# A change to a kernel

A Trainium2 kernel in raw Bass. Each change is traced through the code before it is run; then its result is given, and at the end why.

## The inputs

The reference program's inputs, by name, type and shape:

~~~text
x: float32 [2, 1024, 256]
ctx_1024: float32 [2, 77, 256]
L0_attn_ln_w: float32 [256]
L0_attn_ln_b: float32 [256]
L0_attn_in_proj_w: float32 [1160, 256]
L0_attn_conv_w: float32 [640, 1, 4]
L0_attn_conv_b: float32 [640]
L0_attn_dt_bias: float32 [8]
L0_attn_A_log: float32 [8]
L0_attn_D_skip: float32 [8]
L0_attn_norm_w: float32 [512]
L0_attn_out_proj_w: float32 [256, 512]
L0_ffn_gate_w: float32 [64, 256]
L0_ffn_gate_b: float32 [64]
L0_ffn_w1: float32 [64, 176, 256]
L0_ffn_w2: float32 [64, 256, 176]
L0_ffn_w3: float32 [64, 176, 256]
L0_ffn_ws1: float32 [352, 256]
L0_ffn_ws2: float32 [256, 352]
L0_ffn_ws3: float32 [352, 256]
~~~

## The kernel

This version passes the check below. Parts that the changes do not touch are left out, as marked.

~~~python
from contextlib import ExitStack
import numpy as np
import concourse.bass as bass
from concourse import mybir
F32 = mybir.dt.float32
I32 = mybir.dt.int32
U32 = mybir.dt.uint32
BF16 = mybir.dt.bfloat16
ALU = mybir.AluOpType
ACT = mybir.ActivationFunctionType
AX = mybir.AxisListType
P = 128
TOKENS, D = 2048, 256
SEQ = 1024
KD = D // P
TILES = 4
GROUP = TILES * P
GROUPS = TOKENS // GROUP
INNER, STATE, HEADS, HEAD = 512, 64, 8, 64
CONV_DIM, TAPS = INNER + 2 * STATE, 4
CB = CONV_DIM // P
PROJ = 2 * INNER + 2 * STATE + HEADS
CTX = 77
EXPERTS, TOP, CAP, FF = 64, 6, 128, 176
# ... lines 25 to 27 left out
RING, BUF = 8, 4
FIRST, DEEP = TOP, 6
# ... lines 30 to 32 left out
LAST = GROUPS - 1
# ... lines 34 to 39 left out
C_ID, C_LE, C_LT, C_ONE, C_IOTA, C_TOK, C_CARRY, C_PART, C_KEY = 0, 128, 256, 384, 512, 576, 592, 596, 600
C_ALL = C_KEY + EXPERTS
KEY = 2 * EXPERTS * CAP
def constants():
# ... lines 44 to 49 left out
    c[:, C_IOTA:C_IOTA + EXPERTS] = np.arange(EXPERTS)[None, :]
    c[:, C_TOK:C_TOK + TOKENS // P] = i[:, None] + P * np.arange(TOKENS // P)[None, :]
    c[:, C_CARRY:C_CARRY + GROUPS] = (np.arange(GROUPS) * GROUP % SEQ != 0)[None, :]
# ... lines 53 to 62 stand in the diff
    def of(self, g, k=None):
        return (g * self.per + (self.per if k is None else k)) * self.unit
# ... lines 65 to 76 stand in the diff
    TH = TILES * HEADS
    FILLS = 2 * TILES + 2 * TILES + 1
    LIST = FIRST + EXPERTS + RING
    FULL_GROUPS = 2
    SAFE = FULL_GROUPS * GROUP
    with ExitStack() as ctx:
        def sb(name, shape, dt=F32):
            return ctx.enter_context(nc.sbuf_tensor(name, shape, dt))
        def signal(name, per, unit=1, ahead=0):
            return Signal(nc, ctx, name, per, unit, ahead)
        bank = [ctx.enter_context(nc.psum_tensor(f"bank{i}", [P, 512], F32)) for i in range(8)]
        A, B, C, DD = bank[0:2], bank[2:4], bank[4:6], bank[6:8]
        cs = sb("cs", [P, C_ALL])
        ident, le, lt, ones = (cs[:, c:c + P] for c in (C_ID, C_LE, C_LT, C_ONE))
# ... lines 91 to 97 stand in the diff
        conv_b_s = sb("conv_b_s", [P, CB])
        rows8_s = sb("rows8_s", [P, 3, HEADS])
        neg_a = sb("neg_a", [P, HEADS])
        norm_w_s = sb("norm_w_s", [P, INNER // P])
        w_out_s = sb("w_out_s", [P, INNER // P, D])
        gate_s = sb("gate_s", [P, KD, EXPERTS])
# ... lines 104 to 125 left out
        a_s = sb("a_s", [P, TILES, HEADS])
# ... lines 127 to 129 left out
        cum = sb("cum", [P, TILES, HEADS])
        to_end = sb("to_end", [P, TILES, HEADS])
# ... lines 132 to 140 stand in the diff
        state = sb("state", [2 * STATE, TILES + 1, WIDE])
# ... lines 142 to 163 left out
        counts = sb("counts", [P, TILES + 1, EXPERTS], BF16)
# ... lines 165 to 170 left out
        e_num = sb("e_num", [EXPERTS, 6])
        e_hot = sb("e_hot", [EXPERTS, EXPERTS])
        f_hot = sb("f_hot", [EXPERTS, FIRST])
        e_blank = sb("e_blank", [1, RING])
        e_list_i = sb("e_list_i", [1, LIST + 1], I32)
# ... lines 176 to 193 left out
        yo = over(zs, 0, [P, RING, D])
        def up_weights(q, k, n):
            lo = k * W_UP + n * P
            return w_ring[q][:, lo:lo + (P if n < 2 else W_UP - 2 * P)]
# ... lines 198 to 204 stand in the diff
        s_second = signal("s_second", TILES, 16)
# ... lines 206 to 221 left out
        s_z = signal("s_z", TILES)
# ... lines 223 to 236 left out
        s_xs = signal("s_xs", TILES)
        s_btok = signal("s_btok", 1)
# ... lines 239 to 250 stand in the diff
        m_y = signal("m_y", TILES)
# ... lines 252 to 255 left out
        s_yoff = signal("s_yoff", TILES * HEADS)
# ... lines 257 to 285 left out
        s_elg = signal("s_elg", TILES)
# ... lines 287 to 293 left out
        m_rank = signal("m_rank", TILES)
        s_fits = signal("s_fits", 2 * TILES)
# ... lines 296 to 306 left out
        m_cnt = signal("m_cnt", 3)
        s_elist = signal("s_elist", 5)
# ... lines 309 to 332 left out
        def half_bank(banks, t):
            return banks[t // 2][:, t % 2 * D:(t % 2 + 1) * D]
        def score(t):
            return C[t // 2][:, t % 2 * P:t % 2 * P + CTX]
# ... lines 337 to 343 stand in the diff
            for g in range(LAST):
                scan(g)
                tail_and_front(g, g + 1)
            finale(LAST)
        def turned(g, t):
            return (DD if g == LAST and t < 2 else B)[t % 2]
# ... lines 350 to 353 left out
        def pair_end(t):
            return t // 2 * 2 + 2
# ... lines 356 to 362 left out
            def of(self, sig, back=0):
                n = self.j + 1 - back
                return n * sig.per * sig.unit if self.turn is None else (self.turn * RING + n) * (sig.per * sig.unit)
# ... lines 366 to 392 left out
        def number_of(engine, at, top, least=0):
            return engine.value_load(e_list_i[0:1, at], min_val=least, max_val=top)
        @block.sync
        def _(sp):
# ... lines 397 to 403 left out
            sp.dma_start(cs[:], cst).then_inc(s_const.sem, 16)
# ... lines 405 to 411 stand in the diff
            sp.dma_start(ws3_s[:], ws3).then_inc(s_shared.sem, 16)
            for n, (lo, hi) in enumerate(SB):
                sp.dma_start(ws2_s[0:hi - lo, n, :], ws2[lo:hi, :]).then_inc(s_shared.sem, 16)
            def fill_rows(lo, hi):
                sp.dma_start(rows_dram[lo * CAP:hi * CAP].rearrange("(n p) w -> p n w", p=P),
                             blank[:].unsqueeze(1).to_broadcast([P, hi - lo, ROW])).then_inc(s_table.sem, 16)
            def fill_sum(lo, hi):
                sp.dma_start(acc[lo * P:hi * P].rearrange("(n p) d -> p n d", p=P),
                             blank[:, 0:D].unsqueeze(1).to_broadcast([P, hi - lo, D])).then_inc(s_second.sem, 16)
            def move_c(g):
                sp.wait_ge(s_conv.sem, s_conv.of(g))
                if g:
                    sp.wait_ge(m_g.sem, m_g.of(g - 1))
# ... lines 425 to 430 stand in the diff
            def scan(g):
                if g:
# ... lines 433 to 435 left out
                sp.dma_start(ctx_s[:], ctx_in[g]).then_inc(ctx_loaded.sem, 16)
                sp.dma_start(ctx_t_s[:], ctx_t[g]).then_inc(ctx_loaded.sem, 16)
                if g:
# ... lines 439 to 452 stand in the diff
                if g == 0:
# ... lines 454 to 460 left out
                if g == 1:
# ... lines 462 to 468 stand in the diff
            def entry(at):
# ... lines 470 to 477 left out
            sp.wait_ge(m_y.sem, m_y.of(LAST))
            for q in range(FIRST):
                load_expert(q, full[q])
            sp.wait_ge(t_yg.sem, t_yg.of(LAST))
# ... lines 482 to 529 left out
        def _(pool):
# ... lines 531 to 621 left out
            def add_early(step):
                rows, index, b = yo[:, step.slot(), :], tab_s[:, step.slot(), :], step.odd()
# ... lines 624 to 671 left out
            def add_rows(step):
                rows, index, b = yo[:, step.slot(-1), :], tab_s[:, step.slot(-1), :], step.odd(-1)
# ... lines 674 to 695 left out
        def _(act):
            act.wait_ge(s_early.sem, s_early.of(0))
            act.activation(neg_a[:], rows8_s[:, 1, :], ACT.Exp).then_inc(s_exp_a.sem, 1)
            def channels(g):
                for t in range(TILES):
# ... lines 701 to 703 left out
                    for k in range(KD):
                        ins = act.activation(xnt[:, k, t * P:(t + 1) * P], DD[t % 2][:, k * P:(k + 1) * P],
# ... lines 706 to 711 left out
            def raw_x(g, c):
# ... lines 713 to 715 left out
                if g and c == 0:
                    act.wait_ge(m_y.sem, m_y.of(g - 1))
# ... lines 718 to 720 left out
                act.activation(conv[:, c, :], DD[c % 2][:], ACT.Identity,
# ... lines 722 to 724 left out
                act.activation(conv[:, c, :], conv[:, c, :], ACT.Silu).then_inc(s_conv.sem, 1)
# ... lines 726 to 737 stand in the diff
                act.activation(b_tok[:].rearrange("p t n -> p (t n)"), C[0][:, 0:TILES * STATE], ACT.Copy).then_inc(s_btok.sem, 1)
            def front(g):
# ... lines 740 to 744 left out
                conv_act(g, 1)
# ... lines 746 to 752 stand in the diff
                act.activation(e_cum[:].rearrange(flat), cum[:].rearrange(flat), ACT.Exp).then_inc(s_ecum.sem, 1)
                act.activation(e_end[:].rearrange(flat), to_end[:].rearrange(flat), ACT.Exp).then_inc(s_ecum.sem, 1)
                for half in range(2):
                    side = slice(half * STATE, (half + 1) * STATE)
# ... lines 757 to 767 stand in the diff
                        act.wait_ge(s_drop.sem, s_drop.of(g, 2 * t + half + 1))
                        pair = m_s[:, t, half * (HEADS // 2):(half + 1) * (HEADS // 2), :]
                        act.activation(pair, pair, ACT.Exp, scale=-1.0).then_inc(s_decay.sem, 1)
# ... lines 771 to 823 left out
            def tail_and_front(g, f):
# ... lines 825 to 836 left out
                conv_act(f, 2)
# ... lines 838 to 846 stand in the diff
                if step.needs(4 - ahead):
                    act.wait_ge(m_h.sem, step.of(m_h, 4 - ahead))
                act.activation(xb_t[:, step.buf(ahead)].rearrange("p k c -> p (k c)"), turned_rows(step, ahead)[:, 0:D],
# ... lines 850 to 898 left out
        def _(dve):
# ... lines 900 to 959 left out
            def dt_after(g):
                dve.wait_ge(s_u.sem, s_u.of(g))
                dve.tensor_scalar(dt_den[:], dt_u[:], 2.0, None, ALU.add).then_inc(s_sq.sem, 1)
                dve.wait_ge(s_sq.sem, s_sq.of(g, 1))
                dve.reciprocal(dt_den[:], dt_den[:]).then_inc(s_sq.sem, 1)
                dve.wait_ge(s_sq.sem, s_sq.of(g, 2))
                dve.tensor_tensor(dt_s[:], dt_u[:], dt_den[:], ALU.mult).then_inc(s_sq.sem, 1)
                dve.wait_ge(s_sq.sem, s_sq.of(g, 3))
                dve.tensor_tensor(dt_q[:], dt_s[:], dt_s[:], ALU.mult).then_inc(s_sq.sem, 1)
                dve.wait_ge(s_sq.sem, s_sq.of(g))
                dve.tensor_scalar(dt_p[:], dt_q[:], ATANH[0], None, ALU.mult).then_inc(s_poly.sem, 1)
                for n, c in enumerate(ATANH[1:]):
                    dve.wait_ge(s_poly.sem, s_poly.of(g, n + 1))
                    dve.scalar_tensor_tensor(out=dt_p[:], in0=dt_p[:], scalar=c, in1=dt_q[:],
                                             op0=ALU.add, op1=ALU.mult).then_inc(s_poly.sem, 1)
                dve.wait_ge(s_poly.sem, s_poly.of(g, len(ATANH)))
                dve.scalar_tensor_tensor(out=dt_p[:], in0=dt_p[:], scalar=1.0, in1=dt_s[:],
                                         op0=ALU.add, op1=ALU.mult).then_inc(s_poly.sem, 1)
                dve.wait_ge(s_poly.sem, s_poly.of(g))
                dve.wait_ge(s_dtv.sem, s_dtv.of(g))
                dve.scalar_tensor_tensor(out=dt[:].rearrange(flat), in0=dt_p[:], scalar=2.0,
                                         in1=dt_relu[:], op0=ALU.mult, op1=ALU.add).then_inc(s_dt.sem, 1)
                dve.wait_ge(s_dt.sem, s_dt.of(g, 1))
                if g == 0:
                    dve.wait_ge(s_wout.sem, s_wout.of(0))
                dve.tensor_tensor(a_s[:], dt[:], neg_a[:].unsqueeze(1).to_broadcast([P, TILES, HEADS]),
                                  ALU.mult).then_inc(s_dt.sem, 1)
# ... lines 987 to 993 left out
            def front(g):
# ... lines 995 to 999 left out
                dve.wait_ge(s_weights.sem, s_weights.of(0))
# ... lines 1001 to 1005 left out
                dve.tensor_copy(lt_b[:], lt).then_inc(s_small.sem, 1)
                dve.tensor_copy(ones_b[:], ones).then_inc(s_small.sem, 1)
# ... lines 1008 to 1010 left out
                first_apply(1)
# ... lines 1012 to 1039 stand in the diff
                if g * GROUP % SEQ == 0:
                    dve.memset(state[:, 0, :], 0.0).then_inc(s_state.sem, 1)
# ... lines 1042 to 1044 left out
                dve.tensor_tensor(gm[:], C[0][:].rearrange("p (t l) -> p t l", t=TILES),
                                  le.unsqueeze(1).to_broadcast([P, TILES, P]), ALU.mult).then_inc(s_gm.sem, 1)
                dve.wait_ge(s_gm.sem, s_gm.of(g))
                inputs(g)
            def masked_decay(g, t):
                dve.wait_ge(s_decay.sem, s_decay.of(g, 2 * t + 2))
                dve.tensor_tensor(m_s[:, t], m_s[:, t],
                                  gm[:, t, :].unsqueeze(1).to_broadcast([P, HEADS, P]), ALU.mult).then_inc(s_m.sem, 1)
# ... lines 1053 to 1143 left out
            def choose(g, tiles=ALL):
# ... lines 1145 to 1167 left out
                if tiles[0] == 0:
                    if g:
                        dve.wait_ge(s_counts.sem, s_counts.of(g - 1))
                    dve.tensor_copy(counts[:, 0, :], counts[:, TILES, :]).then_inc(s_counts.sem, 1)
                for t in tiles:
                    dve.wait_ge(s_chosen.sem, s_chosen.of(g, t + 1))
                    dve.wait_ge(s_counts.sem, s_counts.of(g, t + 1))
                    dve.tensor_tensor(counts[:, t + 1, :], counts[:, t, :], chosen[:, t, :], ALU.add).then_inc(s_counts.sem, 1)
            def shared_mult(g, n):
# ... lines 1177 to 1179 left out
                dve.tensor_tensor(hs[0:hi - lo, n, :], shared_banks(g, n)[1][0:hi - lo, :], hs[0:hi - lo, n, :],
# ... lines 1181 to 1188 stand in the diff
                                             in1=cs[:, C_KEY:C_KEY + EXPERTS], op0=ALU.mult, op1=ALU.add).then_inc(s_fits.sem, 1)
                for t in tiles:
                    dve.wait_ge(s_fits.sem, s_fits.of(g, 2 * t + 2))
# ... lines 1192 to 1195 left out
                for t in tiles:
                    dve.wait_ge(s_order.sem, s_order.of(g, t + 1))
                    dve.tensor_scalar(slot_i[:, g % 2, t, :], top_key[:, t, :], -1.0, float(KEY), ALU.mult, ALU.add).then_inc(s_slot.sem, 1)
# ... lines 1199 to 1205 left out
            active, e_rank = e_num[:, 1:2], e_num[:, 2:3]
            is_full, f_rank, is_early = e_num[:, 3:4], e_num[:, 4:5], e_num[:, 5:6]
            def full_flags():
                dve.wait_ge(m_full.sem, m_full.of(0, 1))
                dve.tensor_scalar(is_full, C[1][0:EXPERTS, 0:1], float(CAP), None, ALU.is_ge).then_inc(s_full.sem, 1)
            def full_order():
                dve.wait_ge(m_full.sem, m_full.of(0, 2))
                dve.tensor_copy(f_rank, C[1][0:EXPERTS, 1:2]).then_inc(s_full.sem, 1)
                dve.wait_ge(s_full.sem, s_full.of(0, 2))
                dve.tensor_scalar(is_early, f_rank, float(FIRST), is_full, ALU.is_lt, ALU.mult).then_inc(s_full.sem, 1)
                dve.tensor_scalar(f_hot[:], cs[0:EXPERTS, C_IOTA:C_IOTA + FIRST], f_rank, is_full,
                                  ALU.is_equal, ALU.mult).then_inc(s_full.sem, 1)
            def full_list():
                dve.wait_ge(m_full.sem, m_full.of(0, 3))
                dve.tensor_scalar(e_list_i[:, 0:FIRST], C[1][0:1, 0:FIRST], float(EXPERTS), None, ALU.add).then_inc(s_full.sem, 1)
            def first_counts():
                dve.wait_ge(m_cnt.sem, m_cnt.of(0, 1))
                dve.wait_ge(s_full.sem, s_full.of(0, 3))
                dve.tensor_scalar(active, C[0][0:EXPERTS, 0:1], 1.0, is_early, ALU.min, ALU.subtract).then_inc(s_elist.sem, 1)
            def active_order():
                dve.wait_ge(m_cnt.sem, m_cnt.of(0, 2))
                dve.tensor_copy(e_rank, C[0][0:EXPERTS, 1:2]).then_inc(s_elist.sem, 1)
                dve.wait_ge(s_elist.sem, s_elist.of(0, 2))
                dve.tensor_scalar(e_hot[:], cs[0:EXPERTS, C_IOTA:C_IOTA + EXPERTS], e_rank, active,
                                  ALU.is_equal, ALU.mult).then_inc(s_elist.sem, 1)
            def active_list():
                dve.wait_ge(m_cnt.sem, m_cnt.of(0, 3))
                dve.tensor_scalar(e_list_i[:, FIRST:FIRST + EXPERTS], C[0][0:1, P:P + EXPERTS], float(EXPERTS), None,
                                  ALU.add).then_inc(s_elist.sem, 1)
                dve.tensor_scalar(e_list_i[:, LIST:], C[0][0:1, 2:3], float(FIRST), None,
                                  ALU.add).then_inc(s_elist.sem, 1)
            def tail_and_front(g, f):
                halo(f)
                conv_taps(f, 0)
# ... lines 1240 to 1245 left out
                dt_before(f)
# ... lines 1247 to 1266 stand in the diff
                dve.wait_ge(xb_in[q].sem, step.round(xb_in[q]))
                dve.tensor_copy(weight[:, q:q + 1], xb[q][:, bass.ds(e + D, 1)]).then_inc(s_wt.sem, 1)
# ... lines 1269 to 1360 left out
            dve.wait_ge(s_elist.sem, s_elist.of(0))
# ... lines 1362 to 1364 left out
        def _(pe):
            def blocks(src, dst, n):
                for k in range(n):
                    ins = pe.transpose(dst[:, k * P:(k + 1) * P], src[:, k * P:(k + 1) * P], ident)
                return ins
            def turn_in(g):
                if g == 0:
                    pe.wait_ge(s_const.sem, s_const.of(0))
# ... lines 1373 to 1379 stand in the diff
            def project_z(g, tiles=range(TILES)):
                if g == 0:
                    pe.wait_ge(s_weights.sem, s_weights.of(0))
                for t in tiles:
# ... lines 1384 to 1387 left out
                    if t >= 2:
                        pe.wait_ge(s_z.sem, s_z.of(g, t - 1))
                    for k in range(KD):
                        ins = pe.matmul(DD[t % 2][:], xnt[:, k, t * P:(t + 1) * P], w_in_s[:, k, 0:INNER],
                                        start=(k == 0), stop=(k == KD - 1))
                    ins.then_inc(m_z.sem, 1)
            def project_x(g, c):
# ... lines 1395 to 1400 left out
                for k in range(KD):
                    ins = pe.matmul(DD[c % 2][:], w_in_s[:, k, INNER + c * P:INNER + (c + 1) * P],
                                    xnt[:, k, :], start=(k == 0), stop=(k == KD - 1))
                ins.then_inc(m_x.sem, 1)
            def project_dt(g):
                pe.wait_ge(s_raw.sem, s_raw.of(g, CB - 1))
                for t in range(TILES):
                    for k in range(KD):
# ... lines 1409 to 1424 stand in the diff
                for t in range(TILES):
                    ins = pe.transpose(C[0][:, t * STATE:(t + 1) * STATE], conv[0:STATE, CB - 1, t * P:(t + 1) * P],
                                       ident[0:STATE, 0:STATE])
                ins.then_inc(t_b.sem, 1)
            def front(g):
                turn_in(g)
                for c in range(CB):
# ... lines 1432 to 1464 stand in the diff
                    pe.wait_ge(s_hs.sem, s_hs.of(g - 1))
                if t:
                    pe.wait_ge(s_yoff.sem, s_yoff.of(g, HEADS * t))
                for half, c_rows in enumerate((c_t[:, t * P:(t + 1) * P], conv[STATE:P, CB - 1, t * P:(t + 1) * P])):
                    pe.matmul(half_bank(A[half:half + 1], t % 2), c_rows, state[half * STATE:(half + 1) * STATE, t, :],
                              start=True, stop=True).then_inc(m_off.sem, 1)
            def new_state(g, t):
# ... lines 1472 to 1476 left out
                for half in range(2):
                    pe.matmul(C[1][half * STATE:(half + 1) * STATE, 0:WIDE], b_tok[:, t, :],
                              xdec[:, t, half * WIDE:(half + 1) * WIDE], start=True, stop=True).then_inc(m_state.sem, 1)
            def heads_out(g, t):
# ... lines 1481 to 1486 left out
                for h in range(HEADS):
                    ins = pe.matmul(B[t % 2][:, h * HEAD:(h + 1) * HEAD], m_s[:, t, h, :],
# ... lines 1489 to 1502 stand in the diff
                    if t == TILES - 2:
                        turn_in(g + 1)
# ... lines 1505 to 1511 stand in the diff
            def project_out(g, t):
# ... lines 1513 to 1517 left out
                for k in range(INNER // P):
                    ins = pe.matmul(half_bank(A, t), yg_t[:, t % 2, k, :], w_out_s[:, k, :],
                                    start=(k == 0), stop=(k == INNER // P - 1))
                ins.then_inc(m_out.sem, 1)
# ... lines 1522 to 1532 left out
            def attention_score(g, t):
# ... lines 1534 to 1544 left out
                for k in range(KD):
                    ins = pe.matmul(score(t), xl_t[:, t % 2, k, :], ctx_t_s[:, k, :],
# ... lines 1547 to 1572 left out
            def logits(g, tiles=ALL):
                for t in tiles:
                    pe.wait_ge(s_xft.sem, s_xft.of(g, t + 1))
                    for k in range(KD):
                        ins = pe.matmul(logit(t), xf_t[:, k, t * P:(t + 1) * P], gate_s[:, k, :],
                                        start=(k == 0), stop=(k == KD - 1))
                    ins.then_inc(m_lg.sem, 1)
            def shared_in(g, n):
# ... lines 1581 to 1588 left out
                for k in range(KD):
                    ins = pe.matmul(into[0][0:hi - lo, :], ws1_s[:, k, lo:hi], xf_t[:, k, :],
                                    start=(k == 0), stop=(k == KD - 1))
                ins.then_inc(m_s1.sem, 1)
                if n >= back:
                    pe.wait_ge(s_hm.sem, s_hm.of(g, n + 1 - back))
                for k in range(KD):
                    ins = pe.matmul(into[1][0:hi - lo, :], ws3_s[:, k, lo:hi], xf_t[:, k, :],
                                    start=(k == 0), stop=(k == KD - 1))
                ins.then_inc(m_s3.sem, 1)
            def ranks(g, tiles=ALL):
                if g == 0:
                    pe.wait_ge(s_small.sem, s_small.of(0))
                for t in tiles:
                    pe.wait_ge(s_chosen.sem, s_chosen.of(g, t + 1))
# ... lines 1604 to 1609 stand in the diff
            def shared_out(g, tiles):
                if g:
                    pe.wait_ge(s_hm.sem, s_hm.of(g))
                if g:
                    pe.wait_ge(s_fits.sem, s_fits.of(g))
                pe.wait_ge(s_gm.sem, s_gm.of(min(g + 1, GROUPS - 1)))
                if tiles[0]:
                    pe.wait_ge(s_o.sem, s_o.of(g, tiles[0]))
                for t in tiles:
                    for n, (lo, hi) in enumerate(SB):
                        ins = pe.matmul(half_bank(C, t % 2), hs[0:hi - lo, n, t * P:(t + 1) * P],
                                        ws2_s[0:hi - lo, n, :], start=(n == 0), stop=(n == len(SB) - 1))
                    ins.then_inc(m_sh.sem, 1)
            def tail_and_front(g, f):
# ... lines 1624 to 1631 left out
                project_z(f)
# ... lines 1633 to 1643 stand in the diff
                if step.needs(back - ahead):
                    pe.wait_ge(s_xbt.sem, step.of(s_xbt, back - ahead))
                to = turned_rows(step, ahead)
                for k in range(KD):
                    ins = pe.transpose(to[:, k * P:(k + 1) * P], xb[q][:, k * P:(k + 1) * P], ident)
                ins.then_inc(t_xb.sem, 1)
            def up(step):
# ... lines 1651 to 1655 left out
                for n in range(3):
                    for k in range(KD):
                        w = up_weights(q, k, n)
                        ins = pe.matmul(B[b][0:w.shape[1], n * P:(n + 1) * P], w, xb_t[:, step.buf(), k, :],
# ... lines 1660 to 1677 left out
            def count_full():
                pe.matmul(C[1][0:EXPERTS, 0:1], counts[:, 0, :], ones_b[:, 0:1], start=True, stop=True).then_inc(m_full.sem, 1)
            def order_full():
                pe.wait_ge(s_full.sem, s_full.of(0, 1))
                pe.matmul(C[1][0:EXPERTS, 1:2], lt[0:EXPERTS, 0:EXPERTS], e_num[:, 3:4], start=True, stop=True).then_inc(m_full.sem, 1)
            def list_full():
                pe.wait_ge(s_full.sem, s_full.of(0, 4))
                pe.matmul(C[1][0:1, 0:FIRST], cs[0:EXPERTS, C_PART:C_PART + 1], f_hot[:], start=True, stop=True).then_inc(m_full.sem, 1)
            def count_all(g):
                pe.wait_ge(s_counts.sem, s_counts.of(g))
                pe.wait_ge(s_fits.sem, s_fits.of(g, TILES))
                pe.matmul(C[0][0:EXPERTS, 0:1], counts[:, TILES, :], ones_b[:, 0:1], start=True, stop=True).then_inc(m_cnt.sem, 1)
            def order_active():
                pe.wait_ge(s_elist.sem, s_elist.of(0, 1))
                pe.matmul(C[0][0:EXPERTS, 1:2], lt[0:EXPERTS, 0:EXPERTS], e_num[:, 1:2], start=True, stop=True).then_inc(m_cnt.sem, 1)
            def list_active():
                pe.wait_ge(s_elist.sem, s_elist.of(0, 3))
                pe.matmul(C[0][0:1, P:P + EXPERTS], cs[0:EXPERTS, C_PART:C_PART + 1], e_hot[:], start=True, stop=True)
                pe.matmul(C[0][0:1, 2:3], ones[0:EXPERTS, 0:1], e_num[:, 1:2], start=True, stop=True).then_inc(m_cnt.sem, 1)
# ... lines 1697 to 1710 stand in the diff
                inter(g, 3)
# ... lines 1712 to 1771 left out
            pe.wait_ge(s_o.sem, s_o.of(LAST))
            pe.wait_ge(s_elist.sem, s_elist.of(0))
            n_active = number_of(pe, slice(LIST, LIST + 1), FIRST + EXPERTS, FIRST)
            steps(pe, n_active, step_matmuls)
# ... lines 1776 to 1782 stand in the diff
        return np.ascontiguousarray(np.asarray(a))
    def on_partitions(a):
        a = np.asarray(a)
        return lay(np.swapaxes(a.reshape((a.shape[0] // P, P) + a.shape[1:]), 0, 1))
    ctx_rows = np.asarray(ctx_1024)
    of_group = np.arange(GROUPS) * GROUP // SEQ
    w1, w3, w2 = (np.asarray(w).transpose(0, 2, 1) for w in (L0_ffn_w1, L0_ffn_w3, L0_ffn_w2))
    gap = np.zeros((EXPERTS, D, P // 2 - TAIL), w1.dtype)
    w_up = np.concatenate([w1[:, :, 0:P], w3[:, :, 0:P], w1[:, :, P:], gap, w3[:, :, P:]], axis=2)
    w_up = w_up.reshape(EXPERTS, KD, P, W_UP).transpose(0, 2, 1, 3).reshape(EXPERTS, P, KD * W_UP)
    def and_blank(a):
        return lay(np.concatenate([a, np.zeros_like(a[0:1])]))
# ... lines 1795 to 1801 stand in the diff
        "conv_b": on_partitions(L0_attn_conv_b),
        "rows8": lay(np.broadcast_to(np.stack([np.asarray(a) for a in (L0_attn_dt_bias, L0_attn_A_log, L0_attn_D_skip)])[None],
                                     (P, 3, HEADS))),
        "norm_w": on_partitions(L0_attn_norm_w),
        "w_out": on_partitions(np.asarray(L0_attn_out_proj_w).T),
# ... lines 1807 to 1823 left out
~~~

## The check

Each version is built for the chip and then run in the instruction-level simulator with its race detector on. The run must end, and the outputs must be finite and agree with the reference within bounds. A version can fail by a data race, a semaphore race, a deadlock, NaN or inf, wrong values, a read of memory that it has not written, or a refusal by the build. The simulator fills memory that was never written with NaN and refuses most reads of bytes that still belong to an earlier tile.

## Change 1, to the kernel above

~~~diff
--- before.py
+++ after.py
@@ -53,10 +53,6 @@
     c[:, C_PART] = i - EXPERTS
     c[:, C_KEY:C_KEY + EXPERTS] = KEY - CAP * np.arange(EXPERTS)[None, :]
     return c
-def row_pickers():
-    r = np.arange(3 * TILES * HEADS) % (TILES * HEADS)
-    pick = r[:, None] == np.arange(TILES * HEADS)[None, :]
-    return np.ascontiguousarray(np.broadcast_to(pick[:, :, None], (len(r), TILES * HEADS, P)))
 class Signal:
     def __init__(self, nc, ctx, name, per, unit=1, ahead=0):
         self.sem, self.per, self.unit, self.ahead = ctx.enter_context(nc.semaphore(name)), per, unit, ahead
@@ -65,12 +61,13 @@
     def turn(self, i, k=None):
         k = self.per if k is None else k
         return i * (self.per * self.unit) + (k + self.ahead) * self.unit
-def decoder_layer(nc, x, cst, picks, lnwb, w_in, conv_w, conv_b, rows8, norm_w, w_out, ctx_in, ctx_t,
+def decoder_layer(nc, x, cst, lnwb, w_in, conv_w, conv_b, rows8, norm_w, w_out, ctx_in, ctx_t,
                   gate_t, gate_b, w_main, w_tail, ws1, ws3, ws2, out):
     ROW = D + EXPERTS + 1
     TOK = ROW - 1
     rows_dram = nc.dram_tensor("expert_rows", ((EXPERTS + 1) * CAP, ROW), F32, kind="Internal").ap()
     acc = nc.dram_tensor("second_sum", (TOKENS, D), F32, kind="Internal").ap()
+    sums_dram = nc.dram_tensor("decay_sums", (GROUPS, TILES, HEADS, P), F32, kind="Internal").ap()
     rows_v = rows_dram.rearrange("(e c) w -> e c w", c=CAP)
     x_v = x.rearrange("(g t p) d -> g p t d", p=P, t=TILES)
     out_v = out.rearrange("(g t p) d -> g p t d", p=P, t=TILES)
@@ -91,7 +88,6 @@
         iota = cs[:, C_IOTA:C_IOTA + EXPERTS]
         lt_b = sb("lt_b", [P, P], BF16)
         ones_b = sb("ones_b", [P, P], BF16)
-        pick_s = sb("pick_s", [3 * TH, TH, P], BF16)
         lnwb_s = sb("lnwb_s", [P, 2, KD])
         w_in_s = sb("w_in_s", [P, KD, PROJ])
         conv_w_s = sb("conv_w_s", [P, CB, TAPS])
@@ -132,9 +128,7 @@
         e_cum = sb("e_cum", [P, TILES, HEADS])
         e_end = sb("e_end", [P, TILES, HEADS])
         e_tot = sb("e_tot", [P, TILES, HALF])
-        cum_parts = sb("cum_parts", [3 * TH, P], BF16)
-        cum_mid = sb("cum_mid", [TH, P], BF16)
-        cum_rest = sb("cum_rest", [TH, 2, P])
+        cum_row = sb("cum_row", [TH, P])
         xdec = sb("xdec", [P, TILES, INNER])
         gm = sb("gm", [P, TILES, P])
         m_s = sb("m_s", [P, TILES, HEADS, P])
@@ -198,7 +192,7 @@
         s_const = signal("s_const", 1, 16)
         s_early = signal("s_early", 4, 16)
         s_w_in = signal("s_w_in", 1, 16)
-        s_weights = signal("s_weights", 5, 16)
+        s_weights = signal("s_weights", 4, 16)
         s_shared = signal("s_shared", 5, 16)
         s_blank = signal("s_blank", 2)
         s_table = signal("s_table", FILLS, 16)
@@ -239,12 +233,13 @@
         s_xdt = signal("s_xdt", TILES)
         m_cum = signal("m_cum", 3)
         s_cum = signal("s_cum", 2)
-        s_parts = signal("s_parts", 6)
+        s_row = signal("s_row", 1)
+        row_out = signal("row_out", 1, 16)
+        rows_in_m = [signal(f"rows_in_m{t}", 1, 16) for t in range(TILES)]
         s_ecum = signal("s_ecum", 4)
         s_xdec = signal("s_xdec", TILES)
         m_g = signal("m_g", 1)
         s_gm = signal("s_gm", 1)
-        m_rows = signal("m_rows", 2 * TILES)
         s_drop = signal("s_drop", 2 * TILES)
         s_decay = signal("s_decay", 2 * TILES)
         s_m = signal("s_m", TILES)
@@ -337,7 +332,7 @@
         def logit(t):
             return C[t // 2][:, t % 2 * EXPERTS:(t % 2 + 1) * EXPERTS]
         def rank(t):
-            return C[t // 2][:, D + t % 2 * EXPERTS:D + (t % 2 + 1) * EXPERTS]
+            return C[0][:, D + t * EXPERTS:D + (t + 1) * EXPERTS]
         ALL, PAIRS = range(TILES), (range(0, 2), range(2, 4))
         def rounds(front, scan, tail_and_front, finale):
             front(0)
@@ -405,7 +400,7 @@
             for dst, src in ((lnwb_s, lnwb), (rows8_s, rows8), (conv_w_s, conv_w), (conv_b_s, conv_b)):
                 sp.dma_start(dst[:], src).then_inc(s_early.sem, 16)
             sp.dma_start(w_in_s[:], w_in).then_inc(s_w_in.sem, 16)
-            for dst, src in ((pick_s, picks), (norm_w_s, norm_w), (w_out_s, w_out), (gate_s, gate_t),
+            for dst, src in ((norm_w_s, norm_w), (w_out_s, w_out), (gate_s, gate_t),
                              (gate_b_s, gate_b)):
                 sp.dma_start(dst[:], src).then_inc(s_weights.sem, 16)
             sp.dma_start(ws1_s[:], ws1).then_inc(s_shared.sem, 16)
@@ -425,6 +420,15 @@
                 if g:
                     sp.wait_ge(m_off.sem, m_off.of(g - 1))
                 sp.dma_start(c_t[:], conv[STATE:P, CB - 1, :]).then_inc(c_moved.sem, 16)
+            def spread_rows(g, tiles):
+                if tiles[0] == 0:
+                    sp.wait_ge(s_row.sem, s_row.of(g))
+                    sp.dma_start(sums_dram[g].rearrange("t h l -> (t h) l"), cum_row[:]).then_inc(row_out.sem, 16)
+                    if g:
+                        sp.wait_ge(m_y.sem, m_y.of(g - 1))
+                    sp.wait_ge(row_out.sem, row_out.of(g))
+                for t in tiles:
+                    sp.dma_start(m_s[:, t], sums_dram[g, t].unsqueeze(0).to_broadcast([P, HEADS, P])).then_inc(rows_in_m[t].sem, 16)
             def store_out(g):
                 sp.wait_ge(s_o.sem, s_o.of(g))
                 sp.dma_start(out_v[g], o_s[:]).then_inc(o_out.sem, 16)
@@ -439,14 +443,16 @@
                     store_out(g - 1)
                 if g == 0:
                     for t in range(TILES):
-                        sp.wait_ge(m_rows.sem, m_rows.of(g, 2 * t + 2))
+                        sp.wait_ge(s_decay.sem, s_decay.of(g, 2 * t + 2))
                         fill_rows(8 * t, 8 * t + 4)
                         sp.wait_ge(m_y.sem, m_y.of(g, t + 1))
                         fill_rows(8 * t + 4, 8 * t + 8)
             def front(g):
                 load_x(1)
                 sp.wait_ge(s_blank.sem, s_blank.of(0))
+                spread_rows(g, range(0, 1))
                 move_c(g)
+                spread_rows(g, range(1, TILES))
             def tail_and_front(g, f):
                 if g + 2 < GROUPS:
                     load_x(g + 2)
@@ -462,7 +468,9 @@
                     for t in range(TILES):
                         sp.wait_ge(m_att.sem, m_att.of(g, t + 1))
                         fill_sum(4 * t, 4 * t + 4)
+                spread_rows(f, range(0, 1))
                 move_c(f)
+                spread_rows(f, range(1, TILES))
             def finale(g):
                 scan(g)
             rounds(front, scan, tail_and_front, finale)
@@ -726,12 +734,13 @@
             def small_exp(g):
                 act.wait_ge(s_dtv.sem, s_dtv.of(g, 2))
                 act.activation(dt_u[:], dt_abs[:], ACT.Exp, scale=-1.0).then_inc(s_u.sem, 1)
-            def token_major(g):
+            def rows_of_x(g):
                 for t in range(TILES):
                     act.wait_ge(t_x.sem, t_x.of(g, t + 1))
                     if g and t == 0:
                         act.wait_ge(s_xdt.sem, s_xdt.of(g - 1))
                     act.activation(xs[:, t, :], DD[t % 2][:], ACT.Copy).then_inc(s_xs.sem, 1)
+            def rows_of_b(g):
                 act.wait_ge(t_b.sem, t_b.of(g))
                 if g:
                     act.wait_ge(m_state.sem, m_state.of(g - 1))
@@ -746,7 +755,8 @@
                 gate_z(g)
                 for c in range(2, CB):
                     conv_act(g, c)
-                token_major(g)
+                rows_of_x(g)
+                rows_of_b(g)
             def scan(g):
                 act.wait_ge(s_cum.sem, s_cum.of(g))
                 act.wait_ge(m_cum.sem, m_cum.of(g))
@@ -757,11 +767,11 @@
                     total = C[1][side, TH:2 * TH].rearrange("p (t h) -> p t h", h=HEADS)
                     act.activation(e_tot[side], total[:, :, half * HALF:(half + 1) * HALF], ACT.Exp).then_inc(s_ecum.sem, 1)
                 for t in range(TILES):
+                    act.wait_ge(rows_in_m[t].sem, rows_in_m[t].of(g))
                     for half in range(2):
-                        act.wait_ge(m_rows.sem, m_rows.of(g, 2 * t + half + 1))
                         for j in range(HEADS // 2):
                             h = half * (HEADS // 2) + j
-                            ins = act.activation(m_s[:, t, h, :], DD[half][:, j * P:(j + 1) * P], ACT.Relu,
+                            ins = act.activation(m_s[:, t, h, :], m_s[:, t, h, :], ACT.Relu,
                                                  scale=-1.0, bias=cum[:, t, h:h + 1])
                         ins.then_inc(s_drop.sem, 1)
                     for half in range(2):
@@ -838,9 +848,10 @@
                 shared_act(g, 0)
                 conv_act(f, 3)
                 shared_act(g, 1)
+                rows_of_x(f)
                 conv_act(f, 4)
                 shared_act(g, 2)
-                token_major(f)
+                rows_of_b(f)
             def rows_out(step, ahead):
                 back = 1 - ahead
                 act.wait_ge(t_xb.sem, step.of(t_xb, -ahead))
@@ -1012,28 +1023,20 @@
                 dt_before(g)
                 conv_taps(g, 2)
                 conv_taps(g, 3)
+                dt_after(g)
                 conv_taps(g, 4)
-                dt_after(g)
                 scan_in(g)
             def scan_in(g):
                 dve.wait_ge(m_cum.sem, m_cum.of(g))
                 if g:
-                    dve.wait_ge(m_rows.sem, m_rows.of(g - 1))
-                rows = C[1][0:TH, 2 * TH:2 * TH + P]
-                dve.tensor_copy(cum_parts[0:TH, :], rows).then_inc(s_parts.sem, 1)
+                    dve.wait_ge(row_out.sem, row_out.of(g - 1))
+                dve.tensor_copy(cum_row[:], C[1][0:TH, 2 * TH:2 * TH + P]).then_inc(s_row.sem, 1)
+                if g:
+                    dve.wait_ge(s_drop.sem, s_drop.of(g - 1))
                 dve.tensor_copy(cum[:].rearrange(flat), C[1][:, 0:TH]).then_inc(s_cum.sem, 1)
-                dve.wait_ge(s_parts.sem, s_parts.of(g, 1))
-                dve.tensor_tensor(cum_rest[:, 0, :], rows, cum_parts[0:TH, :], ALU.subtract).then_inc(s_parts.sem, 1)
                 dve.wait_ge(s_cum.sem, s_cum.of(g, 1))
                 dve.tensor_tensor(to_end[:].rearrange(flat), C[1][:, TH:2 * TH], cum[:].rearrange(flat),
                                   ALU.subtract).then_inc(s_cum.sem, 1)
-                dve.wait_ge(s_parts.sem, s_parts.of(g, 2))
-                dve.tensor_copy(cum_mid[:], cum_rest[:, 0, :]).then_inc(s_parts.sem, 1)
-                dve.wait_ge(s_parts.sem, s_parts.of(g, 3))
-                dve.tensor_tensor(cum_rest[:, 1, :], cum_rest[:, 0, :], cum_mid[:], ALU.subtract).then_inc(s_parts.sem, 1)
-                dve.tensor_copy(cum_parts[TH:2 * TH, :], cum_mid[:]).then_inc(s_parts.sem, 1)
-                dve.wait_ge(s_parts.sem, s_parts.of(g, 4))
-                dve.tensor_copy(cum_parts[2 * TH:3 * TH, :], cum_rest[:, 1, :]).then_inc(s_parts.sem, 1)
             def scan_start(g):
                 if g:
                     dve.wait_ge(s_state.sem, s_state.of(g - 1))
@@ -1181,8 +1184,8 @@
                                   ALU.mult).then_inc(s_hm.sem, 1)
             def place(g, tiles=ALL):
                 for t in tiles:
-                    if t % 2 == 0:
-                        dve.wait_ge(m_rank.sem, m_rank.of(g, pair_end(t)))
+                    if t == tiles[0]:
+                        dve.wait_ge(m_rank.sem, m_rank.of(g, tiles[-1] + 1))
                     dve.scalar_tensor_tensor(out=fits[:, t, :], in0=rank(t), scalar=float(CAP),
                                              in1=chosen[:, t, :], op0=ALU.is_lt, op1=ALU.mult).then_inc(s_fits.sem, 1)
                     dve.scalar_tensor_tensor(out=key[:, t, :], in0=rank(t), scalar=-1.0,
@@ -1247,20 +1250,20 @@
                 if g + 2 < GROUPS:
                     first_norm(g + 2)
                 attention_sums(g)
+                dt_after(f)
                 attention_out(g)
                 router_rows(g)
                 if g + 2 < GROUPS:
                     first_apply(g + 2)
                 conv_taps(f, 3)
                 choose_max(g)
-                dt_after(f)
                 choose(g)
+                scan_in(f)
                 shared_mult(g, 0)
                 conv_taps(f, 4)
                 shared_mult(g, 1)
                 place(g)
                 shared_mult(g, 2)
-                scan_in(f)
             def keep_weight(step, at):
                 e = number_of(dve, at, EXPERTS)
                 q = step.slot()
@@ -1373,7 +1376,7 @@
                 for t in range(TILES):
                     pe.wait_ge(s_xh.sem, s_xh.of(g, t + 1))
                     if g and t == 0:
-                        pe.wait_ge(s_drop.sem, s_drop.of(g - 1))
+                        pe.wait_ge(s_xs.sem, s_xs.of(g - 1))
                     if t >= 2:
                         pe.wait_ge(s_xnt.sem, s_xnt.of(g, t - 1))
                     blocks(xh[:, t, :], DD[t % 2], KD).then_inc(t_xh.sem, 1)
@@ -1409,16 +1412,17 @@
                         ins = pe.matmul(DD[1][:, t * HEADS:(t + 1) * HEADS], xnt[:, k, t * P:(t + 1) * P],
                                         w_in_s[:, k, PROJ - HEADS:], start=(k == 0), stop=(k == KD - 1))
                 ins.then_inc(m_dt.sem, 1)
-            def token_major(g):
-                pe.wait_ge(s_z.sem, s_z.of(g))
+            def turn_x(g):
                 for t in range(TILES):
                     if t == 0:
+                        pe.wait_ge(s_z.sem, s_z.of(g))
                         pe.wait_ge(s_conv.sem, s_conv.of(g, CB - 1))
                     if t >= 2:
                         pe.wait_ge(s_xs.sem, s_xs.of(g, t - 1))
                     for c in range(INNER // P):
                         ins = pe.transpose(DD[t % 2][:, c * P:(c + 1) * P], conv[:, c, t * P:(t + 1) * P], ident)
                     ins.then_inc(t_x.sem, 1)
+            def turn_b(g):
                 pe.wait_ge(s_conv.sem, s_conv.of(g))
                 if g:
                     pe.wait_ge(s_fits.sem, s_fits.of(g - 1))
@@ -1432,33 +1436,25 @@
                     project_x(g, c)
                 project_dt(g)
                 project_z(g)
-                token_major(g)
-                scan_in(g)
-            def scan_in(g):
+                decay_sums(g)
+                turn_x(g)
+                turn_b(g)
+                b_times_c(g)
+            def decay_sums(g):
                 pe.wait_ge(s_dt.sem, s_dt.of(g))
+                if g:
+                    pe.wait_ge(s_elg.sem, s_elg.of(g - 1))
                 a_all = a_s[:].rearrange(flat)
                 pe.matmul(C[1][:, 0:TH], le, a_all, start=True, stop=True).then_inc(m_cum.sem, 1)
                 pe.matmul(C[1][:, TH:2 * TH], ones, a_all, start=True, stop=True).then_inc(m_cum.sem, 1)
                 pe.matmul(C[1][0:TH, 2 * TH:2 * TH + P], a_all, le, start=True, stop=True).then_inc(m_cum.sem, 1)
+            def b_times_c(g):
                 pe.wait_ge(c_moved.sem, c_moved.of(g))
                 pe.wait_ge(s_btok.sem, s_btok.of(g))
                 for t in range(TILES):
                     ins = pe.matmul(C[0][:, t * P:(t + 1) * P], conv[0:STATE, CB - 1, t * P:(t + 1) * P],
                                     c_t[:, t * P:(t + 1) * P], start=True, stop=True)
                 ins.then_inc(m_g.sem, 1)
-            def rows(g, t):
-                if t == 0:
-                    pe.wait_ge(s_parts.sem, s_parts.of(g))
-                for half in range(2):
-                    if t:
-                        pe.wait_ge(s_drop.sem, s_drop.of(g, 2 * t - 1 + half))
-                    elif half == 0:
-                        pe.wait_ge(s_xs.sem, s_xs.of(g))
-                    for j in range(HEADS // 2):
-                        h = t * HEADS + half * (HEADS // 2) + j
-                        ins = pe.matmul(DD[half][:, j * P:(j + 1) * P], pick_s[:, h, :], cum_parts[:],
-                                        start=True, stop=True)
-                    ins.then_inc(m_rows.sem, 1)
             def inter(g, t):
                 pe.wait_ge(s_state.sem, s_state.of(g, t + 1))
                 if g and t == 0:
@@ -1489,14 +1485,9 @@
                                     xdt[:, t, h * HEAD:(h + 1) * HEAD], start=(h == 0), stop=(h == HEADS - 1))
                 ins.then_inc(m_y.sem, 1)
             def scan(g):
-                rows(g, 0)
                 for t in range(TILES):
                     inter(g, t)
-                    if t == 0:
-                        rows(g, 1)
                     new_state(g, t)
-                    if t + 2 < TILES:
-                        rows(g, t + 2)
                     if t % 2 and g:
                         shared_out(g - 1, (t - 1, t))
                     heads_out(g, t)
@@ -1505,7 +1496,7 @@
             def turn_yg(g, t):
                 pe.wait_ge(s_yg.sem, s_yg.of(g, t + 1))
                 if g == LAST:
-                    pe.wait_ge(s_drop.sem, s_drop.of(g))
+                    pe.wait_ge(s_xs.sem, s_xs.of(g))
                 elif t < 2:
                     pe.wait_ge(s_ysum.sem, s_ysum.of(g, min(t + 3, TILES)))
                 blocks(yg[:, t, :], turned(g, t), INNER // P).then_inc(t_yg.sem, 1)
@@ -1604,6 +1595,8 @@
                     pe.wait_ge(s_counts.sem, s_counts.of(g, t + 1))
                     if t % 2 == 0:
                         pe.wait_ge(s_elg.sem, s_elg.of(g, pair_end(t)))
+                    if g == LAST and t == 2:
+                        pe.wait_ge(s_fits.sem, s_fits.of(g, 2 * t))
                     pe.matmul(rank(t), lt_b[:], chosen[:, t, :], start=True, stop=False)
                     pe.matmul(rank(t), ones_b[:], counts[:, t, :],
                               start=False, stop=True).then_inc(m_rank.sem, 1)
@@ -1633,11 +1626,13 @@
                 turn_xf(g)
                 logits(g)
                 shared_in(g, 0)
+                decay_sums(f)
                 shared_in(g, 1)
+                turn_x(f)
                 ranks(g)
                 shared_in(g, 2)
-                token_major(f)
-                scan_in(f)
+                turn_b(f)
+                b_times_c(f)
             def rows_in(step, ahead):
                 q, back = step.slot(ahead), 1 if step.early(ahead) else 2
                 pe.wait_ge(xb_in[q].sem, step.round(xb_in[q], ahead))
@@ -1697,14 +1692,9 @@
             def finale(g):
                 early, late = PAIRS
                 step = [Step(None, j) for j in range(FIRST)]
-                rows(g, 0)
                 for t in (0, 1, 2):
                     inter(g, t)
-                    if t == 0:
-                        rows(g, 1)
                     new_state(g, t)
-                    if t + 2 < TILES:
-                        rows(g, t + 2)
                     if t == 1:
                         shared_out(g - 1, early)
                     heads_out(g, t)
@@ -1776,7 +1766,6 @@
 def kernel(x, ctx_1024, L0_attn_ln_w, L0_attn_ln_b, L0_attn_in_proj_w, L0_attn_conv_w, L0_attn_conv_b,
            L0_attn_dt_bias, L0_attn_A_log, L0_attn_D_skip, L0_attn_norm_w, L0_attn_out_proj_w, L0_ffn_gate_w,
            L0_ffn_gate_b, L0_ffn_w1, L0_ffn_w2, L0_ffn_w3, L0_ffn_ws1, L0_ffn_ws2, L0_ffn_ws3):
-    import ml_dtypes
     import concourse.bacc as _bacc
     from concourse.bass_utils import run_bass_kernel_spmd as _run
     def lay(a):
@@ -1795,7 +1784,6 @@
     arrays = {
         "x": lay(np.asarray(x).reshape(TOKENS, D)),
         "cst": constants(),
-        "picks": row_pickers().astype(ml_dtypes.bfloat16),
         "lnwb": lay(np.stack([on_partitions(L0_attn_ln_w), on_partitions(L0_attn_ln_b)], axis=1)),
         "w_in": on_partitions(np.asarray(L0_attn_in_proj_w).T),
         "conv_w": on_partitions(np.asarray(L0_attn_conv_w)[:, 0, :]),
~~~

### Trace

1. Hunks in order.
 - `row_pickers`, `picks`, `pick_s`, `cum_parts`, `cum_mid`, `cum_rest` go. DRAM `sums_dram` and SBUF `cum_row` come.
 - `s_weights` goes from 5 to 4. `s_parts` and `m_rows` go. `s_row`, `row_out` and four `rows_in_m` come.
 - `rank(t)` moves from `C[t // 2]` to `C[0]`, columns 256 + 64t.
 - SP gets `spread_rows`, and the fill waits change to `s_decay`.
 - ACT splits `token_major`, and Relu now works in place on `m_s`.
 - DVE moves `dt_after` and `scan_in` earlier. `place` waits for all ranks of its tiles.
 - PE splits into `decay_sums`, `turn_x`, `turn_b` and `b_times_c`. `rows` goes, and the DD waits change from `s_drop` to `s_xs`.
 - `ranks` gets a wait on `s_fits` at LAST, t = 2.

2. Does the `s_weights` count agree? The tuple now holds norm_w, w_out, gate and gate_b, which is four DMAs of 16, or 64. `signal("s_weights", 4, 16)` also gives 64. It agrees.

3. New DRAM path. DVE writes `cum_row` [32, 128] and increments `s_row`. SP waits for it, stores to `sums_dram[g]`, then waits `row_out.of(g)` before any load. The Trainium skill's page on DMA says only the full completion count orders a dependent DMA, and that wait is the full 16(g+1). Each group has its own DRAM slice. Reuse of `cum_row` waits `row_out.of(g - 1)`. Both sides are ordered.

4. Loads into `m_s[:, t]`: the destination is [128, 8, 128] and the source `sums_dram[g, t]` [8, 128] is repeated over partitions, so each destination element is named once. The previous readers are the `heads_out` matmuls, covered by `sp.wait_ge(m_y.sem, m_y.of(g - 1))`. ACT waits `rows_in_m[t]` at 16(g+1), with one semaphore per tile and one DMA in flight on it. The first loads for g = 0 overwrite nothing. The in-place Relu has equal input and output patterns, and Exp waits `s_drop`. This path closes.

5. Values: `C[1][0:TH, 64:192]` is a_all.T @ le, row (t h), column l. `m_s[p, t, h, l]` receives cum[l] and Relu gives max(0, cum[p] - cum[l]), as the removed pick matmuls did. The layout `(t h) l` matches [TILES, HEADS, P]. Correct, without the bf16 split.

6. Is `cum` overwritten while ACT still uses it as bias? `scan_in(f)` is now earlier, but `dve.wait_ge(s_drop.sem, s_drop.of(g - 1))` stands before the copy. `to_end` was read by an ACT instruction earlier in the same strict FIFO than those drops. Closed.

7. Does SP deadlock? In `front(0)` SP waits `s_row.of(0)` before `move_c(0)`. The producer chain is `dt_after`, `decay_sums`, `scan_in`. None of these needs `c_moved`; only `b_times_c` does, and it comes later. In `tail_and_front`, `scan_in(f)` needs `m_cum` of f, which PE issues after `shared_in(g, 0)`. Nothing printed closes a cycle. The place of `small_exp` in the ACT stream is left out.

8. PE and ACT in the tail: `turn_x(f)` waits `s_conv.of(f, 4)`, meaning `conv_act` 0 to 3, and all z copies. At t = 2 it needs `s_xs` 1. ACT reaches `rows_of_x(f)` after `conv_act(f, 3)` and `shared_act(g, 1)`, both fed by earlier PE and DVE work. `ranks(g)` follows, and then `place(g)` on DVE. `shared_act(g, 2)` comes after `rows_of_x`, and its input comes after `ranks`. No cycle shows.

9. C[1] now holds the decay sums early. `decay_sums(f)` waits `s_elg.of(g)` in full, so the logits in C[1] have been read. With `rank` off C[1], `ranks(g)` does not write that bank. `turn_b` writes C[0] after `s_fits.of(g - 1)`, which is eight per group and covers all four rank tiles now in C[0]. Closed for the groups before LAST. The banks of `shared_in` are left out.

10. DD: `turn_in(g + 1)` now waits `s_xs.of(g)`. The last DD readers of group g are the `xs` copies, since the row matmuls are gone. `turned` at LAST waits the same signal. Closed.

11. `rank` at LAST: columns are 256, 320, 384 and 448, ending at 512, which fits the 2 KiB bank. `ranks(g, late)` writes C[0] while `place(g, early)` could read C[0]. The new `pe.wait_ge(s_fits.sem, s_fits.of(g, 2 * t))` with t = 2 asks for 4, both early tiles. That pair closes.

12. What about the other user of C[0] at LAST? `count_all` waits `s_counts.of(g)` and `s_fits.of(g, TILES)`, then writes `C[0][0:EXPERTS, 0:1]`. `s_fits` has 8 per group, two per tile, so `TILES` = 4 again means tiles 0 and 1. In the old layout those were exactly the rank readers of C[0], because tiles 2 and 3 sat in C[1]. Now tiles 2 and 3 are in C[0] too.

13. Follow the values at LAST = 3. The base is 24, and after the early place `s_fits` = 28. PE passes the wait at 28 and writes rank(2) and rank(3) to C[0]. `m_rank` reaches 16, and DVE starts `place(g, late)`, reading C[0] columns 384:512 on all partitions. `count_all` asks for `s_fits` 28, already met, and for the chosen counts, already complete before the late ranks. If it follows the late ranks, PE writes column 0 of C[0], quadrants 0 and 1, while DVE reads that bank. The PSUM page says a TensorE write and a VectorE read in one bank and quadrant collide even at disjoint columns.

14. If `count_all` stands before the late ranks instead, `first_counts` reads `C[0][0:EXPERTS, 0:1]` on DVE, while `ranks(late)` waits only for `s_fits` 28, `s_chosen`, `s_counts` and `s_elg`. None of these follows `first_counts`. The same bank is then written and read unordered. Only another wait between them would order it. The call order in `finale`, lines 1712 to 1771, is left out.

15. Weighing: the DMA path, the values, the reuse of `m_s` and the non-final groups close. The open place is bank C[0] at LAST. The rank tiles moved in, one guard was added in `ranks`, but the guard in `count_all` still counts only the two early tiles. The forecast is a PSUM bank conflict between a PE write and a DVE read near the late ranks. The hidden call order leaves some chance that another wait covers it.

Verdict before the run: it fails with a data race (chance of passing: 36 in 100).

### Result

The version failed with a data race.

~~~text
PsumBankConflict: PSUM bank conflict (core 0): DVE READ(bank4) and the earlier PE WRITE(bank4) both use PSUM bank 4, partitions 0-31, and nothing orders them: the earlier instruction is PE instruction #850 and engine DVE is only synchronized with PE instructions through #849.
Prior Instruction I-6490 :  PE Matmult wait:S[s_fits]>=28 out=[dt.float32@bank4_set:[[512, 64], [1, 1]]] in=[dt.bfloat16@ones_b_set:[[128, 128], [1, 1]], dt.bfloat16@counts_set+256:[[320, 128], [1, 64]]] start_tensor_calc=True stop_tensor_calc=True tile_size=(128, 64) tile_position=(0, 0)  update:S[m_cnt]++1
Current Instruction I-4569 : DVE TensorScalarPtr wait:S[m_rank]>=16 out=[dt.float32@fits_set+128:[[256, 128], [1, 64]]] in=[dt.float32@bank4_set+384:[[512, 128], [1, 64]], 128, dt.bfloat16@chosen_set+128:[[256, 128], [1, 64]]] op0=AluOpType.is_lt reverse0=False op1=AluOpType.mult reverse1=False apply_transpose=False is_tensor_scalar_addr=False is_scalar_tensor_tensor=True is_tensor_tensor_scan=False negate_second_output=False  update:S[s_fits]++1
~~~

## Trying a fix

Step 13 found it. PE #850, the second rank(3) matmul or `count_all`, is identified by the message as a matmul waiting `s_fits`>=28 and updating `m_cnt`: `count_all`. DVE's rank(2) read at bank4+384 waits `m_rank`>=16, through #849. `count_all` must await all eight `s_fits`.

~~~diff
--- before.py
+++ after.py
@@ -1681,5 +1681,5 @@
             def count_all(g):
                 pe.wait_ge(s_counts.sem, s_counts.of(g))
-                pe.wait_ge(s_fits.sem, s_fits.of(g, TILES))
+                pe.wait_ge(s_fits.sem, s_fits.of(g))
                 pe.matmul(C[0][0:EXPERTS, 0:1], counts[:, TILES, :], ones_b[:, 0:1], start=True, stop=True).then_inc(m_cnt.sem, 1)
             def order_active():
~~~

The wait becomes 32, after the last read of rank(3), so `count_all` and the later list matmuls follow every rank read of C[0]. DVE reaches the rank(2) read synchronized only through PE #849, so it has not waited for `m_cnt`, and `place(g, late)` issues its four counted instructions together; a cycle is unlikely. A second conflict in the left-out part of `finale` remains the main risk. Chance of passing: 87 in 100.

The patched version passed the check.

The pass confirms that `s_fits.of(g)`, 32 at LAST, orders `count_all` behind every rank read of C[0] and closes no cycle; the patched version was not run on a chip. It cures the fault. Given up is `count_all` running beside the late `place` reads. The "must" of the cause holds only while `count_all` writes the bank of the ranks. No other printed wait shows the same slip.

## Why change 1 failed

The deciding rule is in the message and in the Trainium skill's page on PSUM: a TensorE write and a VectorE read in one bank and quadrant at once raise `PSUM_COLLISION`, disjoint columns included. In the kernel above, `return C[t // 2]...` kept ranks 2 and 3 in C[1].

On a chip, readers then mostly get wrong data, so it is exposed whenever the two overlap (not run).

The trace in hindsight. Steps 12 and 13 decided it. Step 13 has one side remark that the printed waits do not bear out: counts "already complete before the late ranks". The last wait on `s_counts` in `ranks` is `s_counts.of(g, t + 1)` with t = 3, four increments, while `choose` gives five per group (one copy, four adds). The order of the `choose` and `place` calls at LAST is left out, so it stays open whether the wait on `s_fits` covers the fifth. The fault does not depend on it. The call order in `finale` was left out, so steps 13 and 14 took both branches. The message settles it: `count_all` comes directly after the late ranks, and no hidden wait covers the pair. Step 14's branch did not arise. The patched version keeps the DRAM path, the `m_s` reuse and the DD waits, which supports steps 3 to 6 and 10 in the simulator only.

To carry over. When a PSUM tile moves to another bank, recount every wait that guards other uses of the new bank, small late matmuls such as `count_all` included. A partial count like `s_fits.of(g, TILES)` may have covered only the tiles that used to be there.
